# A change to a kernel

A Trainium2 kernel in Tile. Each change is traced through the code before it is run; then its result is given, and at the end why.

## The inputs

From the reference program:

~~~python
kernel_name = 'mk_sandwich_d1_jaxref_r2_46a774'
_drawn_inputs = setup_inputs
def setup_inputs(seed: int=0):
    np.random.seed(seed)
    _w = jnp.asarray
    def _L0_attn_setup():
        import jax, jax.numpy as jnp
        import numpy as np
        from jax import lax
        B, T, D, H = (4, 2048, 512, 16)
        d = D // H
        key = jax.random.key(seed)
        k0, k1, k2, k3, k4 = jax.random.split(key, 5)
        s = 1.0 / np.sqrt(D)
        x = jax.random.normal(k0, (B, T, D), dtype=jnp.float32)
        Wv = jax.random.normal(k1, (D, D), dtype=jnp.float32) * s
        Wo = jax.random.normal(k2, (D, D), dtype=jnp.float32) * s
        Wg = jax.random.normal(k3, (H, D), dtype=jnp.float32) * s
        Wb = jax.random.normal(k4, (H, D), dtype=jnp.float32) * s
        return {'x': x, 'Wv': Wv, 'Wo': Wo, 'Wg': Wg, 'Wb': Wb}
    _L0_attn_in = _L0_attn_setup()
    def _L0_ffn_setup():
        import jax, jax.numpy as jnp
        import numpy as np
        LN_EPS = 0.001
        EPS = 1e-05
        QB = 128.0
        def ste_round(x):
            return x + jax.lax.stop_gradient(jnp.round(x) - x)
        key = jax.random.key(seed)
        k1, k2 = jax.random.split(key)
        x = jax.random.normal(k1, (4, 4096, 512), dtype=jnp.float32)
        weight = jax.random.normal(k2, (512, 512), dtype=jnp.float32) * 0.02
        ln_gamma = jnp.ones((512,), dtype=jnp.float32)
        ln_beta = jnp.zeros((512,), dtype=jnp.float32)
        return {'x': x, 'weight': weight, 'ln_gamma': ln_gamma, 'ln_beta': ln_beta}
    _L0_ffn_in = _L0_ffn_setup()
    _d = {'L0_attn_x': _L0_attn_in['x'], 'L0_attn_Wv': _L0_attn_in['Wv'], 'L0_attn_Wo': _L0_attn_in['Wo'], 'L0_attn_Wg': _L0_attn_in['Wg'], 'L0_attn_Wb': _L0_attn_in['Wb'], 'L0_ffn_weight': _L0_ffn_in['weight'], 'L0_ffn_ln_gamma': _L0_ffn_in['ln_gamma'], 'L0_ffn_ln_beta': _L0_ffn_in['ln_beta']}
    _x0 = _d['L0_attn_x']
    _d['L0_attn_x'] = jax.random.normal(jax.random.fold_in(jax.random.key(seed), 1), (4, 4096, 512), dtype=_x0.dtype)
    del _x0
    return _d
def setup_inputs(seed=0):
    import zlib
    import numpy as np
    out = dict(_drawn_inputs(seed))
    spreads = {'L0_ffn_ln_gamma': (1.0, 0.2), 'L0_ffn_ln_beta': (0.0, 0.1)}
    factors = {}
    for name, (base, spread) in spreads.items():
        noise = np.random.default_rng([zlib.crc32(name.encode()), seed]).standard_normal(out[name].shape)
        drawn = base * np.exp(spread * noise) if base else spread * noise
        out[name] = jnp.asarray(drawn.astype(out[name].dtype))
    for name, factor in factors.items():
        out[name] = (out[name] * factor).astype(out[name].dtype)
    return out
~~~

## The kernel

This version passes the check below.

~~~python
from contextlib import ExitStack
import concourse.bass as bass
import concourse.tile as tile
from concourse import bass_isa, mybir
from concourse.masks import make_identity
from concourse._compat import with_exitstack
F32 = mybir.dt.float32
AF = mybir.ActivationFunctionType
ALU = mybir.AluOpType
AX = mybir.AxisListType
P = 128
LN_EPS_OUTER = 1e-5
LN_EPS_FFN = 1e-3
EPS = 1e-5
QB = 128.0
ROUND = 12582912.0
@with_exitstack
def kernel_body(
    ctx: ExitStack,
    tc: tile.TileContext,
    x: bass.AP,
    wv: bass.AP,
    wo: bass.AP,
    wg: bass.AP,
    wb: bass.AP,
    wf: bass.AP,
    ln_g: bass.AP,
    ln_b: bass.AP,
    out: bass.AP,
):
    nc = tc.nc
    B, T, D = x.shape
    H = wg.shape[0]
    DH = D // H
    KC = D // P
    NU = T // DH
    HQ = P // DH
    NQ = H // HQ
    assert D == 512 and DH == 32 and HQ == B == 4 and T % (4 * DH) == 0
    const = ctx.enter_context(tc.tile_pool(name="const", bufs=1))
    dram = ctx.enter_context(tc.tile_pool(name="dram", bufs=1, space=bass.MemoryType.DRAM))
    psum = ctx.enter_context(tc.tile_pool(name="psum", bufs=4, space=bass.MemoryType.PSUM))
    x1_d = dram.tile([NU, P, D], F32, name="x1_d")
    xn_d = dram.tile([NU, P, D], F32, name="xn_d")
    h_d = dram.tile([NU, P, D], F32, name="h_d")
    v_d = dram.tile([NU, P, D], F32, name="v_d")
    def bank(name):
        return psum.tile([P, 512], F32, tag="bank", name=name)
    def quad(name):
        return psum.tile([P, 4, 512], F32, tag="quad", name=name, bufs=1)
    ident = const.tile([P, P], F32, name="ident")
    make_identity(nc, ident)
    mhalf = const.tile([P, H], F32, name="mhalf")
    nc.gpsimd.memset(mhalf, -0.5)
    gmax = const.tile([P, NU], F32, name="gmax")
    negm = const.tile([P, NU], F32, name="negm")
    lng = const.tile([P, KC], F32, name="lng")
    lnb = const.tile([P, KC], F32, name="lnb")
    with nc.allow_non_contiguous_dma(reason="two short vectors, once"):
        nc.sync.dma_start(out=lng, in_=ln_g.rearrange("(k p) -> p k", p=P))
        nc.sync.dma_start(out=lnb, in_=ln_b.rearrange("(k p) -> p k", p=P))
    wq = const.tile([P, KC, D], F32, name="wq")
    nc.sync.dma_start(out=wq, in_=wf.rearrange("(k p) u -> p k u", p=P))
    beta = const.tile([P, 1], F32, name="beta")
    eps2 = const.tile([P, 1], F32, name="eps2")
    def bcast(ap, shape, axis):
        return ap.unsqueeze(axis).to_broadcast(shape)
    def quarters(b):
        return slice(b * DH, (b + 1) * DH)
    def power(pool, t, name):
        r = pool.tile([P, 1], F32, tag="rstd", name=f"rstd_{name}")
        nc.gpsimd.tensor_tensor(r, t, mhalf[:, 0:1], ALU.pow)
        return r
    def rstd_of(pool, var, eps, name):
        t = pool.tile([P, 1], F32, tag="vpe", name=f"vpe_{name}")
        nc.gpsimd.tensor_scalar_add(t, var, eps)
        return power(pool, t, name)
    def mean_var(pool, src, name):
        st = pool.tile([P, 6], F32, tag="st", name=f"st_{name}")
        nc.vector.bn_stats(st, src)
        mv = pool.tile([P, 2], F32, tag="mv", name=f"mv_{name}")
        nc.vector.bn_aggr(mv, st)
        return mv
    with ExitStack() as ph1:
        once = ph1.enter_context(tc.tile_pool(name="once", bufs=1))
        mneg = once.tile([P, DH], F32, name="mneg")
        diag = once.tile([P, DH], F32, name="diag")
        nc.gpsimd.memset(mneg, -1.0)
        nc.gpsimd.memset(diag, 1.0)
        for b in range(B):
            s = quarters(b)
            nc.gpsimd.affine_select(
                out=mneg[s, :], in_=mneg[s, :], compare_op=ALU.is_gt, fill=0.0,
                base=0, pattern=[[1, DH]], channel_multiplier=-1,
            )
        wvbT = once.tile([P, KC, D + 2 * H], F32, name="wvbT")
        woT = once.tile([P, KC, D], F32, name="woT")
        with tc.tile_pool(name="raw", bufs=2) as rawp:
            for w, wt, n in ((wv, wvbT, "wv"), (wo, woT, "wo")):
                raw = rawp.tile([P, KC, D], F32, tag="raw", name=f"raw_{n}")
                nc.sync.dma_start(out=raw, in_=w.rearrange("(o p) i -> p o i", p=P))
                for k in range(KC):
                    ps = bank(f"ps_{n}_{k}")
                    for o in range(KC):
                        nc.tensor.transpose(
                            ps[:, o * P : (o + 1) * P], raw[:, o, k * P : (k + 1) * P], ident
                        )
                    nc.scalar.copy(wt[:, k, 0:D], ps)
            for w, wt, n in ((wb, wvbT[:, :, D : D + H], "wb"), (wg, wvbT[:, :, D + H :], "wg")):
                raw = rawp.tile([H, D], F32, tag="raw_s", name=f"raw_{n}")
                nc.sync.dma_start(out=raw, in_=w)
                ps = bank(f"ps_{n}")
                for k in range(KC):
                    nc.tensor.transpose(
                        ps[:, k * H : (k + 1) * H], raw[:, k * P : (k + 1) * P], ident[:H, :H]
                    )
                nc.scalar.copy(wt, ps[:, : KC * H].rearrange("p (k h) -> p k h", k=KC))
        wm = once.tile([P, KC], F32, name="wm")
        nc.vector.tensor_reduce(wm, woT, AX.X, ALU.add)
        nc.vector.tensor_scalar_mul(wm, wm, -1.0 / D)
        nc.vector.tensor_tensor(woT, woT, bcast(wm, [P, KC, D], 2), ALU.add)
        part = once.tile([P, KC], F32, name="part")
        nc.vector.tensor_reduce(part, wq, AX.X, ALU.add, apply_absolute_value=True)
        nc.vector.tensor_reduce(beta, part, AX.X, ALU.add)
        bsum = once.tile([P, 1], F32, name="bsum")
        nc.gpsimd.partition_all_reduce(bsum, beta, P, bass_isa.ReduceOp.add)
        nc.vector.tensor_scalar_mul(beta, bsum, 1.0 / (D * D))
        rbeta = once.tile([P, 1], F32, name="rbeta")
        nc.vector.tensor_scalar_add(rbeta, beta, EPS)
        nc.vector.reciprocal(rbeta, rbeta)
        nc.vector.tensor_scalar(wq, wq, rbeta, ROUND, ALU.mult, ALU.add)
        nc.vector.tensor_scalar(wq, wq, ROUND, 1.0, ALU.subtract, ALU.min)
        nc.vector.tensor_scalar_max(wq, wq, -1.0)
        nc.vector.tensor_reduce(part, wq, AX.X, ALU.add)
        nc.vector.tensor_scalar_mul(part, part, -1.0 / D)
        nc.vector.tensor_tensor(wq, wq, bcast(part, [P, KC, D], 2), ALU.add)
        nc.vector.tensor_tensor(eps2, beta, beta, ALU.mult)
        nc.vector.reciprocal(eps2, eps2)
        nc.vector.tensor_scalar_mul(eps2, eps2, LN_EPS_OUTER)
        S = once.tile([P, B, NQ, P], F32, name="state")
        nc.vector.memset(S, 0.0)
        NBD = 2
        tbds = []
        for i in range(NBD):
            t_ = once.tile([P, H, P], F32, name=f"tbd_{i}")
            nc.gpsimd.memset(t_, 0.0)
            tbds.append(t_)
        wk = ph1.enter_context(tc.tile_pool(name="wk", bufs=2))
        stat = ph1.enter_context(tc.tile_pool(name="stat", bufs=6))
        cx = [{} for _ in range(NU)]
        sizes = [2, 2, 4, 4, 4]
        NP = 4
        sizes += [2 * NP] * ((NU - sum(sizes)) // (2 * NP))
        firsts = [sum(sizes[:g]) for g in range(len(sizes))]
        assert sum(sizes) == NU
        pairs = {}
        by_seq = "p k (b t) -> p k b t"
        by_head = "p (h d) -> p h d"
        half = D // 2
        HH = H // 2
        def load(i):
            xt = wk.tile([P, D], F32, tag="x", name=f"x_{i}", bufs=4)
            cx[i]["x"] = xt
            for b in range(B):
                nc.sync.dma_start(out=xt[quarters(b), :], in_=x[b, i * DH : (i + 1) * DH, :])
        def x_stats(i):
            cx[i]["mv"] = mean_var(stat, cx[i]["x"], f"a{i}")
        def x_norm(i):
            my = cx[i]
            mv = my.pop("mv")
            rs = rstd_of(stat, mv[:, 1:2], LN_EPS_OUTER, f"a{i}")
            nc.gpsimd.tensor_scalar_mul(negm[:, i : i + 1], mv[:, 0:1], -1.0)
            nb = stat.tile([P, 1], F32, tag="nb", name=f"nb_a{i}")
            nc.gpsimd.tensor_tensor(nb, negm[:, i : i + 1], rs, ALU.mult)
            my["rs"], my["nb"] = rs, nb
        def keys(i):
            my = cx[i]
            my["h"] = wk.tile([P, D], F32, tag="h", name=f"h_{i}")
            nc.scalar.activation(my["h"], my.pop("x"), AF.Identity, bias=my["nb"], scale=my["rs"])
            nc.sync.dma_start(out=h_d[i], in_=my["h"])
        def keys_turn(i):
            my = cx[i]
            h = my["h"]
            ps = bank(f"ps_hT_{i}")
            for k in range(KC):
                nc.tensor.transpose(ps[:, k * P : (k + 1) * P], h[:, k * P : (k + 1) * P], ident)
            hT = wk.tile([P, KC, P], F32, tag="hT", name=f"hT_{i}", bufs=3)
            hN = wk.tile([P, KC, P], F32, tag="hN", name=f"hN_{i}", bufs=3)
            my["hT"], my["hN"] = hT, hN
            nc.scalar.copy(hT.rearrange("p k t -> p (k t)"), ps)
            nc.scalar.copy(
                hN.rearrange(by_seq, b=B)[:, :, :, : DH - 1],
                ps.rearrange("p (k b t) -> p k b t", k=KC, b=B)[:, :, :, 1:],
            )
            if i > 0:
                nc.gpsimd.tensor_copy(
                    cx[i - 1]["hN"].rearrange(by_seq, b=B)[:, :, :, DH - 1 :],
                    hT.rearrange(by_seq, b=B)[:, :, :, 0:1],
                )
            if i == NU - 1:
                nc.gpsimd.memset(hN.rearrange(by_seq, b=B)[:, :, :, DH - 1 :], 0.0)
        def key_squares(i):
            my = cx[i]
            my["sq"] = wk.tile([P, D], F32, tag="sq", name=f"sq_{i}", bufs=1)
            nc.scalar.activation(my["sq"], my.pop("h"), AF.Square)
        def key_sums(i):
            my = cx[i]
            my["ss"] = stat.tile([P, H], F32, tag="ss", name=f"ss_{i}")
            nc.vector.tensor_reduce(
                my["ss"], my.pop("sq").rearrange(by_head, h=H), AX.X, ALU.add
            )
        def key_norms(i):
            my = cx[i]
            ss = my.pop("ss")
            nc.gpsimd.tensor_scalar_max(ss, ss, 1e-24)
            rn = stat.tile([P, H], F32, tag="rn", name=f"rn_{i}")
            nc.gpsimd.tensor_tensor(rn, ss, mhalf, ALU.pow)
            nrm = stat.tile([P, H], F32, tag="nrm", name=f"nrm_{i}")
            nc.gpsimd.tensor_tensor(nrm, ss, rn, ALU.mult)
            my["rn"], my["nrm"] = rn, nrm
        def values(i):
            my = cx[i]
            if i == 0:
                ps = bank("ps_g0")
                for k in range(KC):
                    nc.tensor.matmul(
                        ps[:, :H], lhsT=my["hT"][:, k, :], rhs=wvbT[:, k, D + H :],
                        start=(k == 0), stop=(k == KC - 1),
                    )
                my["gate"] = once.tile([P, H], F32, name="g0")
                nc.scalar.activation(my["gate"], ps[:, :H], AF.Sigmoid)
            my["v"] = wk.tile([P, D], F32, tag="v", name=f"v_{i}")
            my["ps_v"] = ps = bank(f"ps_v1_{i}")
            for k in range(KC):
                nc.tensor.matmul(
                    ps[:, : half + 2 * H], lhsT=my["hN"][:, k, :], rhs=wvbT[:, k, half:],
                    start=(k == 0), stop=(k == KC - 1),
                )
            gb = stat.tile([P, 2, H], F32, tag="gb", name=f"gb_{i}")
            nc.scalar.activation(
                gb, ps[:, half : half + 2 * H].rearrange("p (a h) -> p a h", a=2), AF.Sigmoid
            )
            gr = stat.tile([P, H], F32, tag="gr", name=f"gr_{i}", bufs=22)
            first = my["gate"] if i == 0 else cx[i - 1]["gate"]
            nc.sync.dma_start(out=gr[1:, :], in_=gb[: P - 1, 1, :])
            nc.sync.dma_start(
                out=gr[::DH, :], in_=first[(0 if i == 0 else DH - 1) :: DH, :]
            )
            my["beta"], my["gate"], my["gr"] = gb[:, 0, :], gb[:, 1, :], gr
        def values_out(i, lo):
            my = cx[i]
            s = slice(lo, lo + half)
            hs = slice(lo // DH, lo // DH + HH)
            nc.vector.tensor_tensor(
                my["v"][:, s].rearrange(by_head, h=HH),
                my.pop("ps_v")[:, :half].rearrange(by_head, h=HH),
                bcast(my["nrm"][:, hs], [P, HH, DH], 2), ALU.mult,
            )
            if lo == 0:
                nc.sync.dma_start(out=v_d[i], in_=my.pop("v"))
        def values_rest(i):
            my = cx[i]
            my["ps_v"] = ps = bank(f"ps_v0_{i}")
            for k in range(KC):
                nc.tensor.matmul(
                    ps[:, :half], lhsT=my["hN"][:, k, :], rhs=wvbT[:, k, :half],
                    start=(k == 0), stop=(k == KC - 1),
                )
        def writes(i):
            my = cx[i]
            bet = stat.tile([P, H], F32, tag="bet", name=f"bet_{i}", bufs=22)
            nc.gpsimd.tensor_tensor(bet, my["beta"], my["rn"], ALU.mult)
            nc.gpsimd.tensor_tensor(bet, bet, my["rn"], ALU.mult)
            my["bet"] = bet
            mb = wk.tile([P, H, DH], F32, tag="mb", name=f"mb_{i}", bufs=1)
            nc.gpsimd.tensor_tensor(
                mb.rearrange("p (j q) t -> p j q t", j=HQ),
                bcast(bet.rearrange("p (q j) -> p j q", j=HQ), [P, HQ, NQ, DH], 3),
                mneg.unsqueeze(1).unsqueeze(1).to_broadcast([P, HQ, NQ, DH]), ALU.mult,
            )
            my["mb"] = mb
        def gates(i):
            gr = cx[i]["gr"]
            nc.gpsimd.tensor_tensor(gr, gr, cx[i]["rn"], ALU.mult)
        def grams(i):
            my = cx[i]
            hT = my["hT"]
            my["ps_g"] = ps = quad(f"ps_gram_{i}")
            for q in range(NQ):
                for j in range(HQ):
                    rows = quarters(j)
                    nc.tensor.matmul(
                        ps[:, j, q * P : (q + 1) * P], lhsT=hT[rows, q, :],
                        rhs=hT[rows, q, :], start=True, stop=True,
                    )
        def blocks(i):
            my = cx[i]
            if i % 2 == 0:
                pairs[i // 2] = wk.tile(
                    [P, 2, H, DH], F32, tag="nat", name=f"nat_{i}", bufs=NP + 1
                )
            nat = pairs[i // 2][:, i % 2]
            ps = my.pop("ps_g")
            for b in range(B):
                s = quarters(b)
                nc.scalar.copy(
                    nat[s].rearrange("p (j q) t -> p j q t", j=HQ),
                    ps[s].rearrange("p j (q t) -> p j q t", q=NQ)[:, :, :, s],
                )
            my["nat"] = nat
        def masked(i):
            nat = cx[i].pop("nat")
            nc.gpsimd.tensor_tensor(nat, nat, cx[i].pop("mb"), ALU.mult)
        def invert(g):
            np_ = sizes[g] // 2
            pair = firsts[g] // 2
            na = wk.tile([P, NP, DH, DH], F32, tag="na", name=f"na_{g}", bufs=1)[:, :np_]
            def into(a):
                nc.vector.transpose(na[:, a], pairs.pop(pair + a).rearrange("p u h t -> p t (u h)"))
            def product(s, prs):
                m = DH - 1 - s
                pr = wk.tile([P, NP * (DH // 2) ** 2], F32, tag="pr", name=f"pr_{g}_{s}", bufs=1)
                prs[s] = pr[:, : np_ * m * s].rearrange("p (a t n) -> p a t n", a=np_, n=s)
                nc.vector.tensor_tensor(
                    prs[s], bcast(na[:, :, s + 1 :, s], [P, np_, m, s], 3),
                    bcast(na[:, :, s, :s], [P, np_, m, s], 2), ALU.mult,
                )
            def add(s, prs):
                nc.vector.tensor_tensor(
                    na[:, :, s + 1 :, :s], na[:, :, s + 1 :, :s], prs.pop(s), ALU.add
                )
            def ones():
                nc.vector.tensor_copy(
                    na.rearrange("p a t s -> p a (t s)")[:, :, :: DH + 1],
                    bcast(diag, [P, np_, DH], 1),
                )
            def out(a):
                q = wk.tile([P, 2, H, DH], F32, tag="q", name=f"q_{g}_{a}", bufs=NP + 1)
                nc.vector.transpose(q.rearrange("p u h t -> p t (u h)"), na[:, a])
                for w in range(2):
                    cx[2 * (pair + a) + w]["q"] = q[:, w]
            START = 190
            prs = {}
            ops = [(2 * DH * DH, into, (a,)) for a in range(np_)]
            for s in range(1, DH - 1):
                size = START + np_ * s * (DH - 1 - s)
                ops += [(size, product, (s, prs)), (size, add, (s, prs))]
            ops += [(START, ones, ())] + [(2 * DH * DH, out, (a,)) for a in range(np_)]
            whole = sum(o[0] for o in ops)
            for size, f, args in ops:
                f(*args)
                yield size / whole
        inv = {"ops": None, "done": 0.0, "due": 0.0, "steps": 1}
        def inverses(share):
            inv["due"] += share / inv["steps"]
            while inv["ops"] is not None and inv["done"] < inv["due"] - 1e-9:
                d = next(inv["ops"], None)
                if d is None:
                    inv["ops"] = None
                else:
                    inv["done"] += d
        def fetch(i):
            my = cx[i]
            for t, src in (("h", h_d), ("v", v_d)):
                my[t] = wk.tile([P, D], F32, tag=f"{t}2", name=f"{t}2_{i}", bufs=3)
                nc.sync.dma_start(out=my[t], in_=src[i])
        def expand(i):
            q = cx[i].pop("q")
            for b in range(B):
                s = quarters(b)
                nc.scalar.copy(tbds[i % NBD][s, :, s], q[s])
        def apply(i):
            my = cx[i]
            tbd = tbds[i % NBD]
            psu = bank(f"ps_u_{i}")
            psw = bank(f"ps_w_{i}")
            for qq in range(NQ):
                for src, ps in ((my["v"], psu), (my["h"], psw)):
                    for j in range(HQ):
                        hd = qq * HQ + j
                        nc.tensor.matmul(
                            ps[quarters(j), qq * P : (qq + 1) * P],
                            lhsT=src[:, hd * DH : (hd + 1) * DH], rhs=tbd[:, j * NQ + qq, :],
                            start=True, stop=True,
                        )
            ut = wk.tile([P, NQ, P], F32, tag="ut", name=f"ut_{i}", bufs=1)
            nc.scalar.copy(ut.rearrange("p q t -> p (q t)"), psu)
            wt = wk.tile([P, NQ, P], F32, tag="wt", name=f"wt_{i}", bufs=1)
            nc.scalar.mul(wt.rearrange("p q t -> p (q t)"), psw, -1.0)
            my["ut"], my["wt"] = ut, wt
        def errors(i):
            my = cx[i]
            ut, wt = my.pop("ut"), my.pop("wt")
            ps = bank(f"ps_f_{i}")
            for q in range(NQ):
                nc.tensor.matmul(
                    ps[:, q * P : (q + 1) * P], lhsT=ut[:, q, :], rhs=ident, is_transpose=True,
                    start=(q == 0), stop=False, skip_group_check=True,
                )
            for q in range(NQ):
                for b in range(B):
                    s = quarters(b)
                    nc.tensor.matmul(
                        ps[s, q * P : (q + 1) * P], lhsT=wt[:, q, s], rhs=S[:, b, q, :],
                        start=False, stop=(q == NQ - 1), skip_group_check=True,
                    )
            if i < NU - 1:
                my["e"] = wk.tile([P, D], F32, tag="e", name=f"e_{i}", bufs=1)
                nc.vector.tensor_tensor(
                    my["e"].rearrange(by_head, h=H), ps.rearrange(by_head, h=H),
                    bcast(my["bet"], [P, H, DH], 2), ALU.mult,
                )
            my["o"] = wk.tile([P, D], F32, tag="o", name=f"o_{i}")
            nc.vector.tensor_tensor(my["o"], my["v"], ps, ALU.subtract)
        def outputs(i):
            o3 = cx[i]["o"].rearrange(by_head, h=H)
            nc.gpsimd.tensor_tensor(o3, o3, bcast(cx[i]["gr"], [P, H, DH], 2), ALU.mult)
        def grow(i):
            my = cx[i]
            if i == NU - 1:
                return
            h, e = my["h"], my.pop("e")
            psd = quad(f"ps_ds_{i}")
            for q in range(NQ):
                for b in range(B):
                    s = quarters(b)
                    nc.tensor.matmul(
                        psd[:, b, q * P : (q + 1) * P], lhsT=h[s, q * P : (q + 1) * P],
                        rhs=e[s, q * P : (q + 1) * P], start=True, stop=True,
                    )
            for j in range(HQ):
                s = quarters(j)
                nc.vector.tensor_tensor(
                    S[s, :, :, s], psd[s].rearrange("p b (q d) -> p b q d", q=NQ)[:, :, :, s],
                    S[s, :, :, s], ALU.add,
                )
        def again(i):
            xr = wk.tile([P, D], F32, tag="xr", name=f"xr_{i}", bufs=3)
            cx[i]["xr"] = xr
            for b in range(B):
                nc.sync.dma_start(out=xr[quarters(b), :], in_=x[b, i * DH : (i + 1) * DH, :])
        def turned(i, src, name):
            ps = bank(f"ps_{name}_{i}")
            for k in range(KC):
                nc.tensor.transpose(ps[:, k * P : (k + 1) * P], src[:, k * P : (k + 1) * P], ident)
            return ps
        def squares(i, src, name, **kw):
            junk = wk.tile([P, D], F32, tag="junk", name=f"junk_{name}{i}", bufs=1)
            acc = stat.tile([P, 1], F32, tag="acc", name=f"acc_{name}{i}")
            nc.scalar.activation(junk, src, AF.Square, accum_out=acc, **kw)
            return acc
        def out_turn(i):
            my = cx[i]
            ps = turned(i, my.pop("o"), "oT")
            my["oT"] = wk.tile([P, KC, P], F32, tag="oT", name=f"oT_{i}", bufs=1)
            nc.scalar.copy(my["oT"].rearrange("p k t -> p (k t)"), ps)
        def project(i):
            my = cx[i]
            oT = my.pop("oT")
            my["ps_wo"] = ps = bank(f"ps_wo_{i}")
            for k in range(KC):
                nc.tensor.matmul(
                    ps, lhsT=oT[:, k, :], rhs=woT[:, k, :], start=(k == 0), stop=(k == KC - 1)
                )
            var = squares(i, ps, "b", scale=D**-0.5)
            my["rs_b"] = rstd_of(stat, var, LN_EPS_OUTER, f"b{i}")
        def residual(i):
            my = cx[i]
            x1 = wk.tile([P, D], F32, tag="x1", name=f"x1_{i}", bufs=6)
            nc.vector.scalar_tensor_tensor(
                x1, my.pop("ps_wo"), my.pop("rs_b"), my.pop("xr"), op0=ALU.mult, op1=ALU.add
            )
            nc.sync.dma_start(out=x1_d[i], in_=x1)
            my["x1"] = x1
        def x1_stats(i):
            my = cx[i]
            var = squares(i, my["x1"], "c", bias=negm[:, i : i + 1])
            t = stat.tile([P, 1], F32, tag="vpe", name=f"vpe_c{i}")
            nc.gpsimd.tensor_scalar(
                t, var, (1.0 + LN_EPS_FFN) / D, LN_EPS_OUTER * LN_EPS_FFN, ALU.mult, ALU.add
            )
            rs = power(stat, t, f"c{i}")
            nb = stat.tile([P, 1], F32, tag="nb", name=f"nb_c{i}")
            nc.gpsimd.tensor_tensor(nb, negm[:, i : i + 1], rs, ALU.mult)
            my["rs"], my["nb"] = rs, nb
        def x1_norm(i):
            my = cx[i]
            my["h3"] = wk.tile([P, D], F32, tag="h3", name=f"h3_{i}")
            nc.scalar.activation(
                my["h3"], my["x1"], AF.Identity, bias=my["nb"], scale=my["rs"]
            )
        def x1_turn(i):
            my = cx[i]
            ps = turned(i, my.pop("h3"), "xn")
            my["xn"] = xn = wk.tile([P, D], F32, tag="xn", name=f"xn_{i}", bufs=3)
            for k in range(KC):
                nc.scalar.activation(
                    xn[:, k * P : (k + 1) * P], ps[:, k * P : (k + 1) * P], AF.Identity,
                    bias=lnb[:, k : k + 1], scale=lng[:, k : k + 1],
                )
        def largest(i):
            xn = cx[i]["xn"]
            nc.vector.tensor_reduce(
                gmax[:, i : i + 1], xn, AX.X, ALU.max, apply_absolute_value=True
            )
            nc.sync.dma_start(out=xn_d[i], in_=xn)
        def ternary(i):
            my = cx[i]
            xn = my.pop("xn")
            my["ps_y"] = ps = bank(f"ps_y_{i}")
            for k in range(KC):
                nc.tensor.matmul(
                    ps, lhsT=xn[:, k * P : (k + 1) * P], rhs=wq[:, k, :],
                    start=(k == 0), stop=(k == KC - 1),
                )
            var = squares(i, ps, "y", scale=D**-0.5)
            t = stat.tile([P, 1], F32, tag="vpe", name=f"vpe_y{i}")
            nc.gpsimd.tensor_tensor(t, var, eps2, ALU.add)
            my["rs_y"] = power(stat, t, f"y{i}")
        def finish(i):
            my = cx[i]
            y = wk.tile([P, D], F32, tag="y", name=f"y_{i}")
            nc.vector.scalar_tensor_tensor(
                y, my.pop("ps_y"), my.pop("rs_y"), my.pop("x1"), op0=ALU.mult, op1=ALU.add
            )
            for b in range(B):
                nc.sync.dma_start(out=out[b, i * DH : (i + 1) * DH, :], in_=y[quarters(b), :])
        BACK, AHEAD = "chain's unit", "unit of the blocks"
        plan = (
            (AHEAD, 5, load), (BACK, 2, fetch), (BACK, 0, again),
            (BACK, 0, errors), (AHEAD, -1, blocks), (BACK, -1, out_turn), (AHEAD, 2, keys),
            (AHEAD, 1, key_squares), (AHEAD, 0, values), (BACK, -2, x1_stats),
            (BACK, 0, outputs), (AHEAD, -1, masked), (AHEAD, 0, writes),
            (AHEAD, 0, values_out, half), (AHEAD, 1, key_sums), (BACK, 0, grow),
            (BACK, -5, finish),
            (AHEAD, 3, x_stats), (BACK, 2, expand), (BACK, -2, x1_norm), (BACK, -1, project),
            0.15, (BACK, -1, residual),
            (AHEAD, 2, keys_turn), (AHEAD, 1, key_norms), (AHEAD, 3, x_norm),
            (AHEAD, -1, gates), (AHEAD, 0, values_rest), (AHEAD, 0, values_out, 0),
            (BACK, -3, x1_turn), 0.35, (BACK, -3, largest), (BACK, -4, ternary),
            (BACK, 1, apply), (AHEAD, 0, grams), 0.5,
        )
        FAR = 4 * NP + 3
        steps = [(None, k) for k in range(-5, 3)]
        for i in range(-3, NU + 6):
            k = steps[-1][1] + 1
            steps.append((i, k))
            if -3 < i and k < i + FAR:
                steps.append((None, k + 1))
        at_k = {k: n for n, (_, k) in enumerate(steps)}
        at_i = {i: n for n, (i, _) in enumerate(steps)}
        ready = [at_k[f + n] + 1 for f, n in zip(firsts, sizes)]
        spans = []
        for g, f in enumerate(firsts):
            begin = max(ready[g], spans[-1][1] if g else 0)
            end = at_i[f - 2]
            if g + 1 < len(sizes):
                end = min(end, max(begin + 1, ready[g + 1]))
            assert begin < end
            spans.append((begin, end))
        traced = nc.cur_bb.bb.instructions
        last = {}
        nosync = mybir.DependencyInfo(mybir.DependencyClass.NoSync, mybir.DependencyReason.DATA)
        for n, (i, k) in enumerate(steps):
            seen = len(traced)
            for g, (begin, end) in enumerate(spans):
                if begin == n:
                    inv.update(ops=invert(g), done=0.0, due=0.0, steps=end - begin)
            for item in plan:
                if isinstance(item, float):
                    inverses(item)
                    continue
                base = i if item[0] == BACK else k
                if base is not None and 0 <= base + item[1] < NU:
                    item[2](base + item[1], *item[3:])
            if any(end == n + 1 for _, end in spans):
                inverses(1.0)
            for ins in traced[seen:]:
                if ins.engine in last:
                    tc.add_manual_dep(ins, last[ins.engine], nosync, reason="in the order given")
                last[ins.engine] = ins.name
        for n in range(2):
            y = wk.tile([P, D], F32, tag="y", name=f"y_free{n}")
            nc.gpsimd.memset(y[:, 0:1], 0.0)
    with ExitStack() as ph2:
        once = ph2.enter_context(tc.tile_pool(name="once2", bufs=1))
        wk = ph2.enter_context(tc.tile_pool(name="wk2", bufs=1))
        TOP = QB - EPS
        gpart = once.tile([P, 1], F32, name="gpart")
        nc.vector.tensor_reduce(gpart, gmax, AX.X, ALU.max)
        gamma = once.tile([P, 1], F32, name="gamma")
        nc.gpsimd.partition_all_reduce(gamma, gpart, P, bass_isa.ReduceOp.max)
        qs = once.tile([P, 1], F32, name="qs")
        nc.vector.reciprocal(qs, gamma)
        nc.vector.tensor_scalar_mul(qs, qs, QB)
        ys = once.tile([P, 1], F32, name="ys")
        nc.vector.tensor_scalar(ys, gamma, beta, 1.0 / QB, ALU.mult, ALU.mult)
        ys2 = once.tile([P, 1], F32, name="ys2")
        nc.vector.tensor_tensor(ys2, ys, ys, ALU.mult)
        num = once.tile([P, NU], mybir.dt.int32, name="num")
        nc.gpsimd.iota(num, pattern=[[1, NU]], base=0, channel_multiplier=0)
        col = once.tile([P, NU], F32, name="col")
        nc.vector.tensor_copy(col, num)
        nc.gpsimd.iota(num[:, 0:1], pattern=[[1, 1]], base=0, channel_multiplier=1)
        row = once.tile([P, 1], F32, name="row")
        nc.vector.tensor_copy(row, num[:, 0:1])
        ahead = once.tile([P, NU], F32, name="ahead")
        nc.vector.tensor_scalar(ahead, col, row, None, ALU.is_gt)
        ps = bank("ps_gm")
        nc.tensor.transpose(ps[:, :P], gmax, ident)
        umax = once.tile([P, 1], F32, name="umax")
        nc.vector.tensor_reduce(umax, ps[:, :P], AX.X, ALU.max)
        again_ = once.tile([P, 1], F32, name="again")
        nc.vector.tensor_scalar(again_, umax, qs, TOP, ALU.mult, ALU.is_le)
        nc.vector.tensor_scalar(again_, again_, -1.0, 1.0, ALU.mult, ALU.add)
        ps = bank("ps_place")
        nc.tensor.matmul(ps[:, 0:1], lhsT=ahead, rhs=again_, start=True, stop=True)
        place = once.tile([P, 1], F32, name="place")
        nc.vector.tensor_copy(place, ps[:, 0:1])
        hit = once.tile([P, NU + 1], F32, name="hit")
        nc.vector.tensor_scalar(hit[:, :NU], col, place, again_, ALU.is_equal, ALU.mult)
        both = once.tile([P, 2], F32, name="both")
        nc.vector.tensor_copy(both[:, 0:1], row)
        nc.vector.memset(both[:, 1:2], 1.0)
        ps = bank("ps_list")
        nc.tensor.matmul(ps[0:1, :NU], lhsT=both[:, 0:1], rhs=hit[:, :NU], start=True, stop=True)
        nc.tensor.matmul(ps[0:1, NU : NU + 1], lhsT=both[:, 1:2], rhs=again_, start=True, stop=True)
        todo = once.tile([1, NU + 1], mybir.dt.int32, name="todo")
        nc.vector.tensor_copy(todo, ps[0:1, : NU + 1])
        count = nc.values_load(
            todo[0:1, NU : NU + 1], min_val=0, max_val=NU,
            skip_runtime_bounds_check_because="a count of units",
        )
        with tc.For_i(0, count, 1) as n:
            u = nc.values_load(
                todo[0:1, bass.ds(n, 1)], engines=[mybir.EngineType.SP], min_val=0,
                max_val=NU - 1, skip_runtime_bounds_check_because="the number of a unit",
            )
            xq = wk.tile([P, D], F32, tag="xq", name="xq")
            nc.sync.dma_start(out=xq, in_=xn_d[bass.ds(u, 1)].rearrange("o p d -> (o p) d"))
            x1 = wk.tile([P, D], F32, tag="x1", name="x1")
            nc.sync.dma_start(out=x1, in_=x1_d[bass.ds(u, 1)].rearrange("o p d -> (o p) d"))
            nc.vector.tensor_scalar(xq, xq, qs, TOP, ALU.mult, ALU.min)
            nc.vector.tensor_scalar_max(xq, xq, -TOP)
            ps = bank("ps_again")
            for k in range(KC):
                nc.tensor.matmul(
                    ps, lhsT=xq[:, k * P : (k + 1) * P], rhs=wq[:, k, :],
                    start=(k == 0), stop=(k == KC - 1),
                )
            y = wk.tile([P, D], F32, tag="y", name="y_again")
            var = wk.tile([P, 1], F32, tag="var", name="var")
            nc.scalar.activation(y, ps, AF.Square, scale=D**-0.5, accum_out=var)
            nc.gpsimd.tensor_scalar(var, var, ys2, LN_EPS_OUTER, ALU.mult, ALU.add)
            nc.gpsimd.tensor_tensor(var, var, mhalf[:, 0:1], ALU.pow)
            nc.gpsimd.tensor_tensor(var, var, ys, ALU.mult)
            nc.vector.scalar_tensor_tensor(y, ps, var, x1, op0=ALU.mult, op1=ALU.add)
            for b in range(B):
                nc.sync.dma_start(out=out[b, bass.ds(u * DH, DH), :], in_=y[quarters(b), :])
_INS = [
    "L0_attn_x", "L0_attn_Wv", "L0_attn_Wo", "L0_attn_Wg", "L0_attn_Wb",
    "L0_ffn_weight", "L0_ffn_ln_gamma", "L0_ffn_ln_beta",
]
def kernel(**inputs):
    import numpy as _np
    import concourse.bacc as _bacc
    import concourse.tile as _tile
    from concourse import mybir as _mybir
    from concourse.bass_utils import run_bass_kernel_spmd as _run
    nc = _bacc.Bacc("TRN2", target_bir_lowering=False, num_devices=1)
    arrays, args = {}, []
    for name in _INS:
        a = _np.ascontiguousarray(inputs[name])
        arrays[f"in_{name}_dram"] = a
        args.append(nc.dram_tensor(f"in_{name}_dram", a.shape, _mybir.dt.from_np(a.dtype), kind="ExternalInput").ap())
    shape = tuple(inputs["L0_attn_x"].shape)
    args.append(nc.dram_tensor("out_0_dram", shape, _mybir.dt.float32, kind="ExternalOutput").ap())
    with _tile.TileContext(nc, schedule_with_timeline_sim=True) as tc:
        kernel_body(tc, *args)
    r = _run(nc, [arrays], core_ids=[0])
    return r.results[0]["out_0_dram"]
~~~

## The check

Each version is built for the chip and then run in the instruction-level simulator with its race detector on. The run must end, and the outputs must be finite and agree with the reference within bounds. A version can fail by a data race, a semaphore race, a deadlock, NaN or inf, wrong values, a read of memory that it has not written, or a refusal by the build. The simulator fills memory that was never written with NaN and refuses most reads of bytes that still belong to an earlier tile. Tile gives a tile its slot at its first write; tiles of one tag take their slots in the order in which the code first writes them, while other ready work may be reordered; a deadlock over slots is found when the kernel is built. The race detector takes semaphore waits and drains, with what follows from them, as order. Queue order serves between TensorE's matmuls and transposes, except in the row-tile case below; on another engine it does not order a compute instruction's write after an earlier compute instruction's read, whatever the distance. It also counts as data races, when nothing orders them, two engines on one PSUM bank and 32-partition quadrant, reads included; two matmuls from different row tiles of one tiling mode into one bank and quadrant; and two Pool instructions in which different Q7 cores both read or both write the same 16 partitions, the cores being counted from each operand's start partition. A wait on an engine's compute instruction covers its earlier compute instructions. Most reads of SBUF or PSUM bytes last written under another tensor's name are refused, padding included.

## Change 1, to the kernel above

~~~diff
--- before.py
+++ after.py
@@ -56,11 +56,7 @@
     negm = const.tile([P, NU], F32, name="negm")
     lng = const.tile([P, KC], F32, name="lng")
     lnb = const.tile([P, KC], F32, name="lnb")
-    with nc.allow_non_contiguous_dma(reason="two short vectors, once"):
-        nc.sync.dma_start(out=lng, in_=ln_g.rearrange("(k p) -> p k", p=P))
-        nc.sync.dma_start(out=lnb, in_=ln_b.rearrange("(k p) -> p k", p=P))
     wq = const.tile([P, KC, D], F32, name="wq")
-    nc.sync.dma_start(out=wq, in_=wf.rearrange("(k p) u -> p k u", p=P))
     beta = const.tile([P, 1], F32, name="beta")
     eps2 = const.tile([P, 1], F32, name="eps2")
     def bcast(ap, shape, axis):
@@ -93,62 +89,17 @@
                 out=mneg[s, :], in_=mneg[s, :], compare_op=ALU.is_gt, fill=0.0,
                 base=0, pattern=[[1, DH]], channel_multiplier=-1,
             )
-        wvbT = once.tile([P, KC, D + 2 * H], F32, name="wvbT")
-        woT = once.tile([P, KC, D], F32, name="woT")
-        with tc.tile_pool(name="raw", bufs=2) as rawp:
-            for w, wt, n in ((wv, wvbT, "wv"), (wo, woT, "wo")):
-                raw = rawp.tile([P, KC, D], F32, tag="raw", name=f"raw_{n}")
-                nc.sync.dma_start(out=raw, in_=w.rearrange("(o p) i -> p o i", p=P))
-                for k in range(KC):
-                    ps = bank(f"ps_{n}_{k}")
-                    for o in range(KC):
-                        nc.tensor.transpose(
-                            ps[:, o * P : (o + 1) * P], raw[:, o, k * P : (k + 1) * P], ident
-                        )
-                    nc.scalar.copy(wt[:, k, 0:D], ps)
-            for w, wt, n in ((wb, wvbT[:, :, D : D + H], "wb"), (wg, wvbT[:, :, D + H :], "wg")):
-                raw = rawp.tile([H, D], F32, tag="raw_s", name=f"raw_{n}")
-                nc.sync.dma_start(out=raw, in_=w)
-                ps = bank(f"ps_{n}")
-                for k in range(KC):
-                    nc.tensor.transpose(
-                        ps[:, k * H : (k + 1) * H], raw[:, k * P : (k + 1) * P], ident[:H, :H]
-                    )
-                nc.scalar.copy(wt, ps[:, : KC * H].rearrange("p (k h) -> p k h", k=KC))
-        wm = once.tile([P, KC], F32, name="wm")
-        nc.vector.tensor_reduce(wm, woT, AX.X, ALU.add)
-        nc.vector.tensor_scalar_mul(wm, wm, -1.0 / D)
-        nc.vector.tensor_tensor(woT, woT, bcast(wm, [P, KC, D], 2), ALU.add)
-        part = once.tile([P, KC], F32, name="part")
-        nc.vector.tensor_reduce(part, wq, AX.X, ALU.add, apply_absolute_value=True)
-        nc.vector.tensor_reduce(beta, part, AX.X, ALU.add)
-        bsum = once.tile([P, 1], F32, name="bsum")
-        nc.gpsimd.partition_all_reduce(bsum, beta, P, bass_isa.ReduceOp.add)
-        nc.vector.tensor_scalar_mul(beta, bsum, 1.0 / (D * D))
-        rbeta = once.tile([P, 1], F32, name="rbeta")
-        nc.vector.tensor_scalar_add(rbeta, beta, EPS)
-        nc.vector.reciprocal(rbeta, rbeta)
-        nc.vector.tensor_scalar(wq, wq, rbeta, ROUND, ALU.mult, ALU.add)
-        nc.vector.tensor_scalar(wq, wq, ROUND, 1.0, ALU.subtract, ALU.min)
-        nc.vector.tensor_scalar_max(wq, wq, -1.0)
-        nc.vector.tensor_reduce(part, wq, AX.X, ALU.add)
-        nc.vector.tensor_scalar_mul(part, part, -1.0 / D)
-        nc.vector.tensor_tensor(wq, wq, bcast(part, [P, KC, D], 2), ALU.add)
-        nc.vector.tensor_tensor(eps2, beta, beta, ALU.mult)
-        nc.vector.reciprocal(eps2, eps2)
-        nc.vector.tensor_scalar_mul(eps2, eps2, LN_EPS_OUTER)
         S = once.tile([P, B, NQ, P], F32, name="state")
-        nc.vector.memset(S, 0.0)
         NBD = 2
         tbds = []
         for i in range(NBD):
-            t_ = once.tile([P, H, P], F32, name=f"tbd_{i}")
-            nc.gpsimd.memset(t_, 0.0)
-            tbds.append(t_)
+            tbds.append(once.tile([P, H, P], F32, name=f"tbd_{i}"))
+        wvbT = once.tile([P, KC, D + 2 * H], F32, name="wvbT")
+        woT = once.tile([P, KC, D], F32, name="woT")
         wk = ph1.enter_context(tc.tile_pool(name="wk", bufs=2))
         stat = ph1.enter_context(tc.tile_pool(name="stat", bufs=6))
         cx = [{} for _ in range(NU)]
-        sizes = [2, 2, 4, 4, 4]
+        sizes = [4, 6, 6]
         NP = 4
         sizes += [2 * NP] * ((NU - sum(sizes)) // (2 * NP))
         firsts = [sum(sizes[:g]) for g in range(len(sizes))]
@@ -266,6 +217,8 @@
                     ps[:, :half], lhsT=my["hN"][:, k, :], rhs=wvbT[:, k, :half],
                     start=(k == 0), stop=(k == KC - 1),
                 )
+        def masks(i):
+            return nc.vector if i < sizes[0] else nc.gpsimd
         def writes(i):
             my = cx[i]
             bet = stat.tile([P, H], F32, tag="bet", name=f"bet_{i}", bufs=22)
@@ -273,7 +226,7 @@
             nc.gpsimd.tensor_tensor(bet, bet, my["rn"], ALU.mult)
             my["bet"] = bet
             mb = wk.tile([P, H, DH], F32, tag="mb", name=f"mb_{i}", bufs=1)
-            nc.gpsimd.tensor_tensor(
+            masks(i).tensor_tensor(
                 mb.rearrange("p (j q) t -> p j q t", j=HQ),
                 bcast(bet.rearrange("p (q j) -> p j q", j=HQ), [P, HQ, NQ, DH], 3),
                 mneg.unsqueeze(1).unsqueeze(1).to_broadcast([P, HQ, NQ, DH]), ALU.mult,
@@ -310,7 +263,7 @@
             my["nat"] = nat
         def masked(i):
             nat = cx[i].pop("nat")
-            nc.gpsimd.tensor_tensor(nat, nat, cx[i].pop("mb"), ALU.mult)
+            masks(i).tensor_tensor(nat, nat, cx[i].pop("mb"), ALU.mult)
         def invert(g):
             np_ = sizes[g] // 2
             pair = firsts[g] // 2
@@ -525,6 +478,68 @@
             )
             for b in range(B):
                 nc.sync.dma_start(out=out[b, i * DH : (i + 1) * DH, :], in_=y[quarters(b), :])
+        raws = {}
+        def bring(name, w):
+            r = raws[name] = [
+                wk.tile([P, 2, H, DH], F32, tag="q", name=f"raw_{name}{n}", bufs=NP + 1)
+                .rearrange("p u h t -> p u (h t)") for n in range(2)
+            ]
+            src = w.rearrange("(o p) i -> p o i", p=P)
+            for n in range(2):
+                nc.sync.dma_start(out=r[n], in_=src[:, 2 * n : 2 * n + 2, :])
+        def bring_small(name, w):
+            raws[name] = wk.tile([P, D], F32, tag="xr", name=f"raw_{name}", bufs=3)[:H]
+            nc.sync.dma_start(out=raws[name], in_=w)
+        def turn_weight(name, wt, sums=None):
+            r = raws.pop(name)
+            for k in range(KC):
+                ps = bank(f"ps_{name}_{k}")
+                for o in range(KC):
+                    nc.tensor.transpose(
+                        ps[:, o * P : (o + 1) * P], r[o // 2][:, o % 2, k * P : (k + 1) * P], ident
+                    )
+                if sums is None:
+                    nc.scalar.copy(wt[:, k, 0:D], ps)
+                else:
+                    nc.scalar.activation(
+                        wt[:, k, 0:D], ps, AF.Identity, accum_out=sums[:, k : k + 1]
+                    )
+        def turn_small(name, wt):
+            r = raws.pop(name)
+            ps = bank(f"ps_{name}")
+            for k in range(KC):
+                nc.tensor.transpose(
+                    ps[:, k * H : (k + 1) * H], r[:, k * P : (k + 1) * P], ident[:H, :H]
+                )
+            nc.scalar.copy(wt, ps[:, : KC * H].rearrange("p (k h) -> p k h", k=KC))
+        def centred(w, sums):
+            nc.vector.tensor_scalar_mul(sums, sums, -1.0 / D)
+            for k in range(KC):
+                nc.scalar.activation(w[:, k, :], w[:, k, :], AF.Identity, bias=sums[:, k : k + 1])
+        wm = once.tile([P, KC], F32, name="wm")
+        part = once.tile([P, KC], F32, name="part")
+        bsum = once.tile([P, 1], F32, name="bsum")
+        rbeta = once.tile([P, 1], F32, name="rbeta")
+        def ternary_scale():
+            nc.vector.tensor_reduce(part, wq, AX.X, ALU.add, apply_absolute_value=True)
+            nc.vector.tensor_reduce(bsum, part, AX.X, ALU.add)
+            ones = wk.tile([P, D], F32, tag="junk", name="ones", bufs=1)
+            nc.gpsimd.memset(ones[:, :P], 1.0 / (D * D))
+            ps = bank("ps_beta")
+            nc.tensor.matmul(ps[:, 0:1], lhsT=ones[:, :P], rhs=bsum, start=True, stop=True)
+            nc.scalar.copy(beta, ps[:, 0:1])
+        def ternary_round():
+            nc.vector.tensor_scalar_add(rbeta, beta, EPS)
+            nc.vector.reciprocal(rbeta, rbeta)
+            nc.vector.tensor_scalar(wq, wq, rbeta, ROUND, ALU.mult, ALU.add)
+            nc.vector.tensor_scalar(wq, wq, ROUND, 1.0, ALU.subtract, ALU.min)
+        def ternary_centre():
+            nc.vector.tensor_scalar_max(wq, wq, -1.0)
+            nc.vector.tensor_reduce(part, wq, AX.X, ALU.add)
+            centred(wq, part)
+            nc.vector.tensor_tensor(eps2, beta, beta, ALU.mult)
+            nc.vector.reciprocal(eps2, eps2)
+            nc.vector.tensor_scalar_mul(eps2, eps2, LN_EPS_OUTER)
         BACK, AHEAD = "chain's unit", "unit of the blocks"
         plan = (
             (AHEAD, 5, load), (BACK, 2, fetch), (BACK, 0, again),
@@ -540,16 +555,30 @@
             (BACK, -3, x1_turn), 0.35, (BACK, -3, largest), (BACK, -4, ternary),
             (BACK, 1, apply), (AHEAD, 0, grams), 0.5,
         )
+        lead = (
+            (AHEAD, 5, load), (AHEAD, 1, key_squares), (AHEAD, 2, keys), (AHEAD, 3, x_stats),
+            (AHEAD, 3, x_norm), (AHEAD, 0, values), (AHEAD, 1, key_sums), (AHEAD, 1, key_norms),
+            (AHEAD, -1, blocks), (AHEAD, 2, keys_turn), (AHEAD, -1, masked), 0.3,
+            (AHEAD, 0, values_out, half), (AHEAD, 0, values_rest), (AHEAD, 0, writes), 0.35,
+            (AHEAD, 0, values_out, 0), (AHEAD, -1, gates), (AHEAD, 0, grams), 0.35,
+        )
         FAR = 4 * NP + 3
-        steps = [(None, k) for k in range(-5, 3)]
-        for i in range(-3, NU + 6):
-            k = steps[-1][1] + 1
+        START = sizes[0] + 6
+        steps = [(None, k) for k in range(START)]
+        def most(i):
+            held = [f - p + 2 * NP + 4 for p, f in zip(firsts, firsts[1:]) if p - 2 >= i]
+            return i + min(held + [FAR])
+        k = START - 1
+        for i in range(-2, NU + 6):
+            k += 1
+            assert k <= most(i)
             steps.append((i, k))
-            if -3 < i and k < i + FAR:
-                steps.append((None, k + 1))
+            if k < most(i + 1) - 1:
+                k += 1
+                steps.append((None, k))
         at_k = {k: n for n, (_, k) in enumerate(steps)}
-        at_i = {i: n for n, (i, _) in enumerate(steps)}
-        ready = [at_k[f + n] + 1 for f, n in zip(firsts, sizes)]
+        at_i = {i: n for n, (i, _) in enumerate(steps) if i is not None}
+        ready = [at_k[f + n] for f, n in zip(firsts, sizes)]
         spans = []
         for g, f in enumerate(firsts):
             begin = max(ready[g], spans[-1][1] if g else 0)
@@ -561,24 +590,62 @@
         traced = nc.cur_bb.bb.instructions
         last = {}
         nosync = mybir.DependencyInfo(mybir.DependencyClass.NoSync, mybir.DependencyReason.DATA)
+        done = set()
+        def do(f, *args):
+            if (f, args) not in done and 0 <= args[0] < NU:
+                done.add((f, args))
+                f(*args)
+        def in_order(seen):
+            for ins in traced[seen:]:
+                if ins.engine in last:
+                    tc.add_manual_dep(ins, last[ins.engine], nosync, reason="in the order given")
+                last[ins.engine] = ins.name
+            return len(traced)
+        seen = len(traced)
+        do(load, 0), do(load, 1)
+        bring("wv", wv)
+        bring_small("wb", wb), bring_small("wg", wg)
+        do(load, 2), do(load, 3)
+        nc.sync.dma_start(out=wq, in_=wf.rearrange("(k p) u -> p k u", p=P))
+        bring("wo", wo)
+        with nc.allow_non_contiguous_dma(reason="two short vectors, once"):
+            nc.sync.dma_start(out=lng, in_=ln_g.rearrange("(k p) -> p k", p=P))
+            nc.sync.dma_start(out=lnb, in_=ln_b.rearrange("(k p) -> p k", p=P))
+        nc.vector.memset(S, 0.0)
+        for f in (x_stats, x_norm, keys, keys_turn, key_squares):
+            do(f, 0)
+        for f in (x_stats, x_norm, keys):
+            do(f, 1)
+        do(load, 4)
+        do(key_sums, 0), do(key_norms, 0)
+        turn_weight("wv", wvbT)
+        do(keys_turn, 1), do(key_squares, 1)
+        turn_small("wb", wvbT[:, :, D : D + H])
+        turn_small("wg", wvbT[:, :, D + H :])
+        do(x_stats, 2), do(x_norm, 2)
+        for t_ in tbds:
+            nc.vector.memset(t_, 0.0)
+        between = {
+            0: (ternary_scale,), 1: (lambda: turn_weight("wo", woT, wm), ternary_round),
+            2: (lambda: centred(woT, wm), ternary_centre),
+        }
+        seen = in_order(seen)
         for n, (i, k) in enumerate(steps):
-            seen = len(traced)
             for g, (begin, end) in enumerate(spans):
                 if begin == n:
                     inv.update(ops=invert(g), done=0.0, due=0.0, steps=end - begin)
-            for item in plan:
+            for item in lead if i is None else plan:
                 if isinstance(item, float):
                     inverses(item)
                     continue
                 base = i if item[0] == BACK else k
-                if base is not None and 0 <= base + item[1] < NU:
-                    item[2](base + item[1], *item[3:])
+                if base is not None:
+                    do(item[2], base + item[1], *item[3:])
             if any(end == n + 1 for _, end in spans):
                 inverses(1.0)
-            for ins in traced[seen:]:
-                if ins.engine in last:
-                    tc.add_manual_dep(ins, last[ins.engine], nosync, reason="in the order given")
-                last[ins.engine] = ins.name
+            for f in between.get(n, ()):
+                f()
+            seen = in_order(seen)
         for n in range(2):
             y = wk.tile([P, D], F32, tag="y", name=f"y_free{n}")
             nc.gpsimd.memset(y[:, 0:1], 0.0)
~~~

### Trace

1. Hunks in order.
- The loads of `lng`, `lnb`, `wq` move into a new prologue.
- The weight preparation, the `raw` pool and the memsets of `S` and `tbds` are removed here; `sizes` starts `[4, 6, 6]`.
- `masks(i)`: the `mb` and `nat` products run on VectorE for i < 4.
- New helpers: raw weights use tags `q` (bufs 5) and `xr` (bufs 3), `ones` uses `junk` (bufs 1); `beta` comes from a matmul; centring moves to ScalarE.
- New `lead` order, `steps`, `most`; `ready` loses `+ 1`.
- `do`, `in_order`, the prologue, `between`.

2. Steps. `sizes` = 4, 6, 6, then 14 of 8; `firsts` = 0, 4, 10, 16, 24, ... `START` = 10, so n = 0..9 are `(None, 0..9)`. `held` terms f − p + 12: p=0 gives 16, p=4 and p=10 give 18, later 20. So `most(-2)` = 14, `most(-1)` = 17, `most(i)` = i+18 for i ≤ 8, and i+19 afterwards.
n10 (−2,10), n11 (None,11), n12 (−1,12), n13 (None,13), n14 (0,14), n15 (None,15), n16 (1,16), n17 (None,17), n18 (2,18), n19 (None,19), n20 (3,20). Since 20 < 21 is false, single steps follow to n25 (8,25). Then `most(9)` = 28 gives n26 (None,26), n27 (9,27), and k = i+18 from there on. The assert holds and n = k throughout.

3. Spans. `ready` = 4, 10, 16, 24, 32, ... g0: end `min(at_i[-2]=10, 10)` gives (4,10). g1 (10,16), g2 (16,24), g3 (24,32) with `at_i[14]` = 32, g4 (32,40), and so on to g16 (128,136). All have begin < end.

4. Does `into(a)` pop a pair before `masked` is written, now that `+ 1` is gone? A span begins at k = f+n, and the last unit f+n−1 gets `blocks` and `masked` at offset −1 in that step. In `lead` both precede `0.3`; in `plan` both precede `0.15`. The generator runs nothing until `inverses`. Closed by that order.

5. Is `q` written before `expand`? `expand(f)` runs at i = f−2: `expand(0)` at n10, after g0 is flushed at n9 by `inverses(1.0)`. That call adds 1/steps to a `due` of about 1, so the generator is exhausted. `expand(16)` runs at n32, where g3 ends; `expand(120)` at n136.

6. Tag `q`, five slots. Allocations: raw_wv0, raw_wv1, raw_wo0, raw_wo1, then g0 takes two. The sixth reuses a raw slot freed by `turn_weight("wv")` in the prologue. g1 writes three by the end of n15. `expand(0..3)` run at n10, 12, 14, 16, so pair 1 is held until n16: at most 2+3 = 5. g2 writes three near n23; `expand` has reached unit 8 at n23, so pair (8,9) is held: 4. g3 writes four near n30–31; `expand(14)` is n30, `expand(15)` n31, so pair (14,15) is held: 1+4 = 5. If `out` starts at n30, pair (12,13) was freed at n29. Fits exactly.

7. Tag `nat`, five slots. A pair for unit u is written at k = u+1 and freed by `into`. Before g0's `into` at n4: pairs 0, 1. At n10: pairs 2, 3, 4. At n24: pairs 8–11, and pair 12 at n25. Do all `into` calls precede pair 13 at n27? Each costs 2048 of about 61 000; four are 0.134, while step 24 gives 0.125. The third leaves done at 0.10 < 0.125, so the fourth runs in step 24. Room remains.

8. Tags `gr` and `bet`, 22 slots. `gr(u)` is written at k = u and freed by `outputs` at i = u. The largest k − i is 18, so 19 are live. `bet` likewise, freed by `errors`. Within 22.

9. Short tags in the `lead` order.
`x` (4): prologue loads 0–3; `load(4)` follows `keys(0)`. At n0 `load(5)` needs x1, read by `keys(1)` in the prologue. Step k: `load(k+5)` needs `keys(k+1)`, done in step k−1.
`h` (2): `keys(2)` at n0 needs h0, freed by `key_squares(0)`. In `lead`, `key_squares(k+1)` precedes `keys(k+2)`. In `plan`, `keys(k+2)` needs h(k), squared in step k−1.
`sq` (1): `key_squares(1)` follows `key_sums(0)`; `key_sums(1)` at n0 precedes `key_squares(2)` at n1.
`hT`, `hN` (3): `keys_turn(k+2)` needs unit k−1, finished in step k−1. `values(0)` needs the last column of hN0, written in the prologue by `keys_turn(1)`.
`mb` (1): `masked(k-1)` precedes `writes(k)`. The `quad`: `blocks(k-1)` precedes `grams(k)`.
`xr` (3): two raws, read by `turn_small` in the prologue; `again(0)` is at n14.

10. Is a cycle possible through the SP queue? Its order is load0, load1, wv, wb, wg, load2, load3, wq, wo, lng, lnb, h_d[0], h_d[1], load4. None before h_d[0] needs a freed slot. `load(4)` waits on `keys(0)`, which is earlier on ScalarE. No cycle.

11. PSUM tag `bank`, four slots. In `lead`, ps_v1 is held from `values` to `values_out(half)`, with ps_hT and, at unit 0, ps_g0 beside it. `turn_weight` banks are emptied at once by ScalarE, and `ps_beta` too. `plan` carries no `ps_y` over a lead step except `ternary(i-4)` to `finish`, one bank; the first is `ternary(0)` at n21, and the only later lead step is n26: 1+2 ≤ 4.

12. Other state across interleaved lead steps: `ut`/`wt` from `apply(i+1)` are untouched by `lead`. `rs`/`nb` of `x_norm` live one step in six slots; `rs_y` lives two steps across n26, with about five `rstd` allocations: rs_y, x_norm at n26, then x1_stats, project come after or before `finish` at n27, giving three. Fine.

13. First reads. `wvbT` is complete in the prologue before `values(0)`. `woT` is written at n1 and centred at n2; `project(0)` is at n16. `wm` comes from `accum_out`, one column per k, the row sum over output features, as the removed reduce gave. `wq`, `eps2` are finished at n2; `S` and `tbds` are cleared in the prologue. `beta`: `lhsT=ones[:, :P]` filled with 1/D² times `bsum` gives the total over partitions on every row, the old mean. Only written columns of `ones` are read. `r[o // 2][:, o % 2, ...]` selects chunk o of `src`, 512 elements each.

14. Engines. GpSimd touches no PSUM. The VectorE `masks` inputs all start at partition 0, and the `mb` pattern has three free dims. In-place `activation` with an SBUF `[P,1]` bias is legal in form. Removed with the old block: waits that Tile derives from the tile accesses, which it derives again for the new writers. SBUF shrinks by the `raw` pool.

15. Weighing. No certain fault was found. The tightest places are the `q` slots, full at 5 in steps 15 and 31, and `ready` without `+ 1`, closed by `(AHEAD, -1, masked)` standing before the first `inverses` share. The riskiest new access is raw weights sharing tag `q`, closed by `turn_weight("wo", ...)` at n1 before g0's `out`. A slot deadlock at build is the leading residual risk; the forecast is a pass.

Verdict before the run: it passes the check (chance of passing: 77 in 100).

### Result

The version passed the check.

## Why change 1 passed

A near version deadlocked:

~~~text
DeadlockException: Deadlock detected!
Tile ps_ds_8_4182 (needed by I-4183, InstMatmult from kernel.py::380) is waiting for a slot of tag 'quad' of pool 'psum' (bufs=1); all of that tag's slots are held by ps_gram_26_4110.
If the tiles on a line above must be live at the same time, raise bufs= for their tag or give some of them another tag.
  line 745, in kernel: with _tile.TileContext(nc, schedule_with_timeline_sim=True) as tc:
~~~

From that version to this one:

~~~diff
--- before.py
+++ after.py
@@ -567,15 +567,15 @@
         steps = [(None, k) for k in range(START)]
         def most(i):
-            held = [f for p, f in zip(firsts, firsts[1:]) if p - 2 >= i]
-            return held[0] + 2 * (NP + 1) if held else NU + FAR + 6
+            held = [f - p + 2 * NP + 4 for p, f in zip(firsts, firsts[1:]) if p - 2 >= i]
+            return i + min(held + [FAR])
         k = START - 1
         for i in range(-2, NU + 6):
-            more = k < min(i + FAR, most(i))
-            k += more
-            steps.append((i, k if more else None))
-            if k < min(i + FAR, most(i + 1)):
+            k += 1
+            assert k <= most(i)
+            steps.append((i, k))
+            if k < most(i + 1) - 1:
                 k += 1
                 steps.append((None, k))
-        at_k = {k: n for n, (_, k) in enumerate(steps) if k is not None}
+        at_k = {k: n for n, (_, k) in enumerate(steps)}
         at_i = {i: n for n, (i, _) in enumerate(steps) if i is not None}
         ready = [at_k[f + n] for f, n in zip(firsts, sizes)]
~~~

The tightest place is PSUM tag `quad` (`bufs=1`), shared by `grams` and `grow`. `grams(k)` fills the slot at the end of a step, and only the ScalarE copies of `blocks(k)` free it. The rule comes from the code: `blocks` is an AHEAD item at −1, so it runs before `(BACK, 0, grow)` only if the step after `grams(k)` carries k+1.

Here `k += 1` and `steps.append((i, k))` give every plan step a new k. `most(i)` now grows with i, so `assert k <= most(i)` holds, with equality from (4, 22) on, as at (8, 26). In that step `blocks(25)` frees the slot, `grow(8)` uses it, and `grams(26)` follows.

In the near version `most(8)` is 16 + 10 = 26. After step (7, 26), `more` is 26 < min(27, 26), false, so the next step is (8, None). Its AHEAD items are skipped, and `grow(8)` asks for the slot while `grams(26)` holds it. That is the pair in the message: `ps_ds_8_4182` waits on `ps_gram_26_4110`.

`blocks(26)` comes only in step (None, 27). `in_order` puts it on ScalarE behind the work of step (8, None), which closes the cycle: that work includes the `squares` of `project(7)`, which reads matmuls queued on TensorE behind `grow(8)`. Tile found this while building, so no program existed. This version on a chip: not run.

The trace in hindsight. The forecast was right. Step 2's "n = k throughout" decided it, but step 9 checked `quad` without `grow`, the real risk.

Step 2: "20 < 21 is false"; it is true, giving (None,21), (4,22), (8,26), (None,27), then k = i+19.
Step 3: "`at_i[14]` = 32" is 33; "(128,136)" is (128,137).
Step 5: `expand(16)` "n32" is n33, one step after g3's end at 32; "n136" is n137.
Step 6: "unit 8 at n23" is 7; "`expand(14)` is n30" is n31; `expand(15)` "n31" is n32; "freed at n29" is n30.
Step 7: "61 000" is 67 654; "0.134" is 0.121; "0.10" is 0.091.
Step 8: "18, so 19" is 19, so 20.
Steps 11, 12: "n21" is n22; "n26" is n27; "`finish` at n27" is n28.
Step 14: "SBUF shrinks by the `raw` pool" is unsupported; that pool was closed before `wk` and `stat` were opened.
Step 15: "full at 5 in steps 15" is 4.
The build settles the slot doubts; step 14's "legal in form" was a guess.

To carry over. When a change rewrites the step list of a hand-ordered pipeline, list every writer of each `bufs=1` tag and check, on the recomputed steps, that the reader freeing the slot is issued before the next writer. Look hardest at steps that skip one group of stages.
